# A change to a kernel

A Trainium2 kernel in Tile for eight cores. Each change is traced through the code before it is run; then its result is given, and at the end why.

## The inputs

From the reference program:

~~~python
kernel_name = 'mk_adj_preln_d2_adj_128_77babb'
~~~

The reference program's inputs, by name, type and shape, before any split over the cores:

~~~text
x: bfloat16 [8, 2048, 128]
adj: bfloat16 [2048, 2048]
L0_gnn_Theta1: bfloat16 [640, 128]
L0_gnn_bias: bfloat16 [128]
L1_gnn_w: bfloat16 [128, 128]
L1_gnn_a_src: bfloat16 [128]
L1_gnn_a_dst: bfloat16 [128]
~~~

## The kernel

This version passes the check below.

~~~python
from concourse import mybir, bass, libnrt
A = mybir.AluOpType
AF = mybir.ActivationFunctionType
BF = mybir.dt.bfloat16
F32 = mybir.dt.float32
NB = 16
EPS = 1e-5
POOL_TT = {(1, 1), (1, 2), (2, 2), (0, 3), (2, 3)}
def input_shard_spec():
    return {"x": (("core_a", "core_b", "hbm"), None, None)}
def route(arm, dst_rank):
    lg = arm.logical - arm.logical % 8 + dst_rank
    lg %= libnrt.TRN2_NUM_CORES_PER_NODE
    pd = libnrt.logical_to_physical_core_id(lg, arm.node_id_4, trn_type="TRN2")
    ps = arm.pa.phys
    pa = libnrt.PhysicalAddress.from_phys(pd)
    assert pd // 8 == ps // 8
    return pa, libnrt.get_dma_mask_from_physical(ps, pd)
def arrivals(arm, dst_rank):
    n = 0
    base = arm.logical - arm.logical % 8
    pd = libnrt.logical_to_physical_core_id((base + dst_rank) % 128, arm.node_id_4, trn_type="TRN2")
    for r in range(8):
        ps = libnrt.logical_to_physical_core_id((base + r) % 128, arm.node_id_4, trn_type="TRN2")
        n += libnrt.get_dma_mask_from_physical(ps, pd).bit_count()
    return n
def kernel(tc, ins, outs):
    nc = tc.nc
    x, adj = ins["x"], ins["adj"]
    out = outs[0]
    pid = nc.partition_id()
    def rows(ap):
        return ap.rearrange("(c p t) f -> p c t f", c=4, t=4)
    evd = nc.dram_tensor("evd", [4, 8, 128, 512], BF)
    groups = [list(range(8))]
    with tc.sbuf_pool(name="sb", bufs=1) as sb, tc.sbuf_pool(name="wk", bufs=3) as wk, \
            tc.psum_pool(name="pp", bufs=2) as pp:
        xs = sb.tile([128, NB, 128], BF, name="xs")
        a = [sb.tile([128, 2048], BF, name=f"a{k}") for k in range(NB)]
        th = sb.tile([128, 5, 128], BF, name="th")
        wext = sb.tile([128, 129], BF, name="wext")
        bias = sb.tile([1, 128], BF, name="bias")
        asd = sb.tile([128, 2, 128], BF, name="asd")
        for c in range(4):
            nc.sync.dma_start(out=xs[:, 4 * c:4 * c + 4, :], in_=rows(x[0])[:, c])
        av = rows(adj)
        for k in range(NB):
            nc.sync.dma_start(out=a[k][:], in_=av[:, k // 4, k % 4])
            if k == 2:
                nc.sync.dma_start(out=th[:], in_=ins["L0_gnn_Theta1"].rearrange("(m f) o -> f m o", m=5))
                nc.sync.dma_start(out=wext[:, 0:128], in_=ins["L1_gnn_w"][:, :])
                nc.sync.dma_start(out=bias[:], in_=ins["L0_gnn_bias"].rearrange("(a f) -> a f", a=1))
                nc.sync.dma_start(out=asd[:, 0, :], in_=ins["L1_gnn_a_src"].rearrange("(a f) -> a f", a=1).to_broadcast([128, 128]))
                nc.sync.dma_start(out=asd[:, 1, :], in_=ins["L1_gnn_a_dst"].rearrange("(a f) -> a f", a=1).to_broadcast([128, 128]))
        own = sb.tile([128, 2048], BF, name="own")
        nc.sync.dma_start(out=own[:], in_=adj.rearrange("(s t) w -> s t w", t=4)[bass.ds((pid // 4 + 2) * 128, 128), bass.ds(pid % 4, 1), :]
                          .rearrange("s a w -> s (a w)"))
        idn = sb.tile([128, 128], BF, name="idn")
        nc.gpsimd.memset(idn[:], 0.0)
        nc.gpsimd.affine_select(out=idn[:], in_=idn[:], pattern=[[-1, 128]], compare_op=A.not_equal,
                                fill=1.0, base=0, channel_multiplier=1)
        ones = sb.tile([1, 128], BF, name="ones")
        nc.gpsimd.memset(ones[:], 1.0)
        zer = sb.tile([1, 258], BF, name="zer")
        nc.gpsimd.memset(zer[:], 0.0)
        epst = sb.tile([128, 1], F32, name="epst")
        nc.gpsimd.memset(epst[:], EPS)
        def layernorm(src, dst):
            st = wk.tile([128, 4, 6], F32, name="st")
            mv = wk.tile([128, 4, 2], F32, name="mv")
            for t in range(4):
                nc.vector.bn_stats(st[:, t, :], src[:, t, :])
                nc.vector.bn_aggr(mv[:, t, :], st[:, t, :])
            rs = wk.tile([128, 4], F32, name="rs")
            nc.scalar.activation(rs[:], mv[:, :, 1], AF.Ln, bias=epst[:])
            nc.scalar.activation(rs[:], rs[:], AF.Exp, scale=-0.5)
            nm = wk.tile([128, 4], F32, name="nm")
            nc.vector.scalar_tensor_tensor(nm[:], mv[:, :, 0], -1.0, rs[:], A.mult, A.mult)
            for t in range(4):
                nc.scalar.activation(dst[:, t, :], src[:, t, :], AF.Relu, bias=nm[:, t:t + 1], scale=rs[:, t:t + 1])
        nc.scalar.preload_act_table_set("natural_log_exp_and_others")
        h0 = [sb.tile([128, 4, 128], BF, name=f"h0_{c}") for c in range(4)]
        h0T = [sb.tile([128, 8, 128], BF, name=f"h0T_{c}") for c in range(2)]
        for c in range(4):
            layernorm(xs[:, 4 * c:4 * c + 4, :], h0[c][:])
        t24 = wk.tile([128, 128], F32, name="t24")
        nc.vector.tensor_tensor(t24[:], th[:, 2, :], th[:, 4, :], A.add)
        thA = sb.tile([128, 128], BF, name="thA")
        nc.vector.tensor_tensor(thA[:], th[:, 0, :], t24[:], A.subtract)
        thB = sb.tile([128, 128], BF, name="thB")
        nc.vector.tensor_tensor(thB[:], th[:, 1, :], th[:, 3, :], A.add)
        thC = sb.tile([128, 128], BF, name="thC")
        nc.vector.tensor_scalar(thC[:], t24[:], 2.0, None, A.mult)
        wa = sb.tile([128, 2], F32, name="wa")
        for q in range(2):
            tmp = wk.tile([128, 128], F32, name="wtmp")
            nc.vector.tensor_tensor(tmp[:], wext[:, 0:128], asd[:, q, :], A.mult)
            nc.vector.reduce_sum(wa[:, q:q + 1], tmp[:], axis=mybir.AxisListType.X)
        nc.vector.tensor_copy(wext[:, 128:129], wa[:, 1:2])
        wsb = sb.tile([128, 128], BF, name="wsb")
        nc.vector.memset(wsb[:], 1.0)
        nc.vector.tensor_scalar(wsb[:], wsb[:], wa[:, 0:1], None, A.mult)
        mA = [[sb.tile([128, 4, 512], BF, name=f"mA{jc}{ic}") for ic in range(2)] for jc in range(4)]
        mB = [sb.tile([128, 8, 512], BF, name=f"mB{jc}") for jc in range(4)]
        wv = [a[k][:].rearrange("p (c q t) -> p c t q", c=4, t=4) for k in range(NB)]
        wo = own[:].rearrange("p (c q t) -> p c t q", c=4, t=4)
        p1T = [sb.tile([128, 512], BF, name=f"p1T{c}") for c in range(4)]
        p1v = [p1T[c][:].rearrange("p (q t) -> p t q", t=4) for c in range(4)]
        with tc.psum_pool(name="p1", bufs=1) as p1:
            acc = [p1.tile([128, 512], F32, name=f"acc{q}") for q in range(4)]
            for k in range(NB):
                for q in range(4):
                    nc.tensor.matmul(acc[q][:], lhsT=h0[k // 4][:, k % 4, :], rhs=a[k][:, 512 * q:512 * q + 512],
                                     start=(k == 0), stop=(k == NB - 1))
                if k < 8 and k % 2 == 1:
                    for jc in range(4):
                        pt = pp.tile([128, 4, 256], BF, name="pt")
                        for t in range(4):
                            for kk in range(2):
                                nc.tensor.transpose(pt[:, t, 128 * kk:128 * kk + 128], wv[k - 1 + kk][:, jc, t, :], idn[:])
                        i0 = 128 * ((k - 1) % 4)
                        nc.vector.tensor_scalar(mA[jc][k // 4][:, :, i0:i0 + 256], pt[:], 0.0, None, A.is_gt)
                if k in (9, 11):
                    h = (k - 9) // 2
                    pt = pp.tile([128, 8, 128], BF, name="pt")
                    for j in range(8):
                        nc.tensor.transpose(pt[:, j, :], h0[2 * h + j // 4][:, j % 4, :], idn[:])
                    nc.scalar.copy(h0T[h][:], pt[:])
            for q in range(4):
                (nc.vector.tensor_copy if q % 2 == 0 else nc.scalar.copy)(p1T[q][:], acc[q][:])
        cc_cm = tc.collective(replica_groups=groups, shared_outs=[m[:] for m in mB] + [evd[:, :, :, :]], sems=8)
        cc = cc_cm.__enter__()
        mo = [sb.tile([128, 512], BF, name=f"mo{jc}") for jc in range(4)]
        for h in range(2):
            pt = pp.tile([128, 8, 128], BF, name="pt")
            for j in range(8):
                nc.tensor.transpose(pt[:, j, :], wo[:, 2 * h + j // 4, j % 4, :], idn[:])
            for g in range(2):
                nc.vector.tensor_scalar(mo[2 * h + g][:].rearrange("p (a b) -> p a b", a=4), pt[:, 4 * g:4 * g + 4, :], 0.0, None, A.is_gt)
        Z = [sb.tile([128, 4, 128], BF, name=f"Z{c}") for c in range(4)]
        for c in range(4):
            pz = pp.tile([128, 4, 128], F32, name="pz")
            for t in range(4):
                nc.tensor.matmul(pz[:, t, :], lhsT=h0T[c // 2][:, 4 * (c % 2) + t, :], rhs=thB[:], start=True, stop=False)
                nc.tensor.matmul(pz[:, t, :], lhsT=p1v[c][:, t, :], rhs=thC[:], start=False, stop=True)
            (nc.vector.tensor_copy if c % 2 == 0 else nc.scalar.copy)(Z[c][:], pz[:])
        for jc in range(4):
            inc = cc.remote_dma_broadcast_einops(mB[jc][:], mo[jc][:], remote_sem=cc.sems[jc], repeat="R p f -> S p R f")
            cc.wait_inc(cc.sems[jc], inc, acquire=[mB[jc][:]])
        x1 = [sb.tile([128, 4, 128], F32, name=f"x1_{c}") for c in range(4)]
        hh = [sb.tile([128, 4, 129], BF, name=f"hh{c}") for c in range(4)]
        dq = [sb.tile([128, 4], F32, name=f"dq{c}") for c in range(4)]
        dv = [sb.tile([128, 4], F32, name=f"dv{c}") for c in range(4)]
        r = sb.tile([128, 4, 512], BF, name="r")
        h2T = [sb.tile([128, 4, 128], BF, name=f"h2T{c}") for c in range(4)]
        def hop2(c):
            pz = pp.tile([128, 4, 128], F32, name="pz")
            for t in range(4):
                for k in range(NB):
                    nc.tensor.matmul(pz[:, t, :], lhsT=wv[k][:, c, t, :], rhs=Z[k // 4][:, k % 4, :], start=(k == 0), stop=False)
                nc.tensor.matmul(pz[:, t, :], lhsT=h0T[c // 2][:, 4 * (c % 2) + t, :], rhs=thA[:], start=False, stop=False)
                nc.tensor.matmul(pz[:, t, :], lhsT=ones[:], rhs=bias[:], start=False, stop=True)
            return pz
        def post(c, pz):
            nc.vector.scalar_tensor_tensor(x1[c][:], pz[:], 0.0, xs[:, 4 * c:4 * c + 4, :], A.max, A.add)
            h2 = wk.tile([128, 4, 128], BF, name="h2")
            layernorm(x1[c], h2)
            pt = pp.tile([128, 8, 128], BF, name="pt")
            for t in range(4):
                nc.tensor.transpose(pt[:, t, :], h2[:, t, :], idn[:])
            nc.scalar.copy(h2T[c][:], pt[:, 0:4, :])
            ps = pp.tile([128, 512], F32, name="ps", tag="pt")
            nc.tensor.matmul(ps[:], lhsT=wsb[:], rhs=h2T[c][:].rearrange("p a b -> p (a b)"), start=True, stop=True)
            nc.scalar.activation(r[:, c, :], ps[:], AF.Exp, scale=0.8)
            for hf in range(2):
                ph = pp.tile([128, 2, 129], F32, name="ps", tag="pt")
                for t in range(2):
                    nc.tensor.matmul(ph[:, t, :], lhsT=h2T[c][:, 2 * hf + t, :], rhs=wext[:], start=True, stop=True)
                b0 = 2 * hf
                nc.scalar.activation(dq[c][:, b0:b0 + 2], ph[:, :, 128], AF.Exp, scale=0.8)
                nc.scalar.activation(dv[c][:, b0:b0 + 2], ph[:, :, 128], AF.Exp, scale=0.2)
                for t in range(2):
                    nc.scalar.activation(hh[c][:, b0 + t, 0:128], ph[:, t, 0:128], AF.Copy, scale=dv[c][:, b0 + t:b0 + t + 1])
                nc.vector.tensor_copy(hh[c][:, b0:b0 + 2, 128], dv[c][:, b0:b0 + 2])
        def T(jc, ic):
            if ic < 2:
                m = mA[jc][ic][:]
                tt = wk.tile([128, 4, 512], BF, name="tt", bufs=4)
                for t in range(4):
                    nc.vector.tensor_scalar(tt[:, t, :], r[:, ic, :], dq[jc][:, t:t + 1], 1.0, A.mult, A.max)
            else:
                m = mB[jc][:, 4 * (ic - 2):4 * (ic - 2) + 4, :]
                tt = wk.tile([128, 4, 512], BF, name="tt", bufs=4)
                tv = tt[:].rearrange("p i (j b) -> p i j b", j=4)
                for t in range(4):
                    nc.vector.tensor_scalar(tv[:, :, t, :], r[:, ic, :].rearrange("p (i b) -> p i b", i=4),
                                            dq[jc][:, t:t + 1], 1.0, A.mult, A.max)
            (nc.gpsimd if (jc, ic) in POOL_TT else nc.vector).tensor_tensor(m, m, tt[:], A.mult)
        def P(jc, jb, ic, ib):
            if ic < 2:
                return mA[jc][ic][:, jb, 128 * ib:128 * ib + 128]
            return mB[jc][:, 4 * (ic - 2) + ib, 128 * jb:128 * jb + 128]
        pg = {}
        def gat(ic, jcs, p2):
            if ic not in pg:
                pg[ic] = [p2.tile([128, 2, 129], F32, name=f"pg{ic}_{h}", tag=f"pg{ic % 2}_{h}") for h in range(2)]
                for h in range(2):
                    nc.tensor.matmul(pg[ic][h][:].rearrange("p a b -> p (a b)"), lhsT=zer[:, 0:128], rhs=zer[:],
                                     start=True, stop=False, skip_group_check=True)
            for jc in jcs:
                for jb in range(4):
                    for t in range(4):
                        nc.tensor.matmul(pg[ic][t // 2][:, t % 2, :], lhsT=P(jc, jb, ic, t), rhs=hh[jc][:, jb, :],
                                         start=False, stop=(jc == 3 and jb == 3), skip_group_check=True)
        res = {}
        def fin(ic):
            res[ic] = wk.tile([128, 4, 128], BF, name="res", bufs=4)
            for h in range(2):
                rc = wk.tile([128, 2], F32, name="rc")
                nc.vector.reciprocal(rc[:], pg[ic][h][:, :, 128])
                for t in range(2):
                    nc.vector.scalar_tensor_tensor(res[ic][:, 2 * h + t, :], pg[ic][h][:, t, 0:128], rc[:, t:t + 1],
                                                   x1[ic][:, 2 * h + t, :], A.mult, A.add)
        ov = out[:, :, :].rearrange("r (c p t) f -> c r p (t f)", c=4, t=4)
        def send(ics):
            for arm in tc.SwitchCoreId([mybir.EngineType.Pool], n=256):
                pa, mask = route(arm, 0)
                for ic in ics:
                    cc.remote_dma(evd[ic, arm.logical % 8], res[ic][:].rearrange("p a b -> p (a b)"),
                                  remote_sem=cc.sems[4 + ic], pid=pa.pnc, routing_id=pa.rid, dma_engine_mask=mask)
                if arm.logical % 8 == 0:
                    for ic in ics:
                        cc.wait_inc(cc.sems[4 + ic], arrivals(arm, 0), acquire=[evd[ic]])
            for ic in ics:
                nc.sync.dma_start(out=ov[ic], in_=evd[ic], cond=pid == 0)
        with tc.psum_pool(name="p2", bufs=1) as p2:
            z0 = hop2(0)
            z1 = hop2(1)
            post(0, z0)
            z2 = hop2(2)
            post(1, z1)
            T(0, 0)
            z3 = hop2(3)
            post(2, z2)
            for jc, ic in [(1, 0), (1, 1), (0, 1)]:
                T(jc, ic)
            post(3, z3)
            for jc, ic in [(2, 0), (2, 1), (1, 2), (0, 2), (2, 2)]:
                T(jc, ic)
            gat(0, [0, 1, 2], p2)
            for jc, ic in [(3, 0), (3, 1), (3, 2)]:
                T(jc, ic)
            gat(1, [0, 1, 2], p2)
            gat(0, [3], p2)
            fin(0)
            for jc, ic in [(0, 3), (1, 3), (2, 3), (3, 3)]:
                T(jc, ic)
            gat(1, [3], p2)
            fin(1)
            gat(2, [0, 1, 2, 3], p2)
            fin(2)
            gat(3, [0, 1, 2, 3], p2)
            fin(3)
            send([0, 1])
            send([2, 3])
        cc_cm.__exit__(None, None, None)
~~~

## The check

Each version is built for the chip and then run in the instruction-level simulator with its race detector on. The run must end, and the outputs must be finite and agree with the reference within bounds. A version can fail by a data race, a semaphore race, a deadlock, NaN or inf, wrong values, a read of memory that it has not written, or a refusal by the build. The simulator fills memory that was never written with NaN and refuses most reads of bytes that still belong to an earlier tile. Tile gives a tile its slot at its first write; tiles of one tag take their slots in the order in which the code first writes them, while other ready work may be reordered; a deadlock over slots is found when the kernel is built.

## Change 1, to the kernel above

~~~diff
--- before.py
+++ after.py
@@ -5,7 +5,6 @@
 F32 = mybir.dt.float32
 NB = 16
 EPS = 1e-5
-POOL_TT = {(1, 1), (1, 2), (2, 2), (0, 3), (2, 3)}
 def input_shard_spec():
     return {"x": (("core_a", "core_b", "hbm"), None, None)}
 def route(arm, dst_rank):
@@ -39,17 +38,23 @@
         a = [sb.tile([128, 2048], BF, name=f"a{k}") for k in range(NB)]
         th = sb.tile([128, 5, 128], BF, name="th")
         wext = sb.tile([128, 129], BF, name="wext")
-        bias = sb.tile([1, 128], BF, name="bias")
+        bias = sb.tile([128, 128], BF, name="bias")
+        nc.vector.memset(bias[:], 0.0)
+        zer = sb.tile([128, 512], BF, name="zer")
+        nc.vector.memset(zer[:], 0.0)
+        one0 = sb.tile([128, 128], BF, name="one0")
+        nc.vector.memset(one0[:], 0.0)
+        nc.vector.memset(one0[0:1, :], 1.0)
         asd = sb.tile([128, 2, 128], BF, name="asd")
         for c in range(4):
             nc.sync.dma_start(out=xs[:, 4 * c:4 * c + 4, :], in_=rows(x[0])[:, c])
         av = rows(adj)
         for k in range(NB):
             nc.sync.dma_start(out=a[k][:], in_=av[:, k // 4, k % 4])
-            if k == 2:
+            if k == 11:
                 nc.sync.dma_start(out=th[:], in_=ins["L0_gnn_Theta1"].rearrange("(m f) o -> f m o", m=5))
                 nc.sync.dma_start(out=wext[:, 0:128], in_=ins["L1_gnn_w"][:, :])
-                nc.sync.dma_start(out=bias[:], in_=ins["L0_gnn_bias"].rearrange("(a f) -> a f", a=1))
+                nc.sync.dma_start(out=bias[0:1, :], in_=ins["L0_gnn_bias"].rearrange("(a f) -> a f", a=1))
                 nc.sync.dma_start(out=asd[:, 0, :], in_=ins["L1_gnn_a_src"].rearrange("(a f) -> a f", a=1).to_broadcast([128, 128]))
                 nc.sync.dma_start(out=asd[:, 1, :], in_=ins["L1_gnn_a_dst"].rearrange("(a f) -> a f", a=1).to_broadcast([128, 128]))
         own = sb.tile([128, 2048], BF, name="own")
@@ -59,13 +64,9 @@
         nc.gpsimd.memset(idn[:], 0.0)
         nc.gpsimd.affine_select(out=idn[:], in_=idn[:], pattern=[[-1, 128]], compare_op=A.not_equal,
                                 fill=1.0, base=0, channel_multiplier=1)
-        ones = sb.tile([1, 128], BF, name="ones")
-        nc.gpsimd.memset(ones[:], 1.0)
-        zer = sb.tile([1, 258], BF, name="zer")
-        nc.gpsimd.memset(zer[:], 0.0)
         epst = sb.tile([128, 1], F32, name="epst")
         nc.gpsimd.memset(epst[:], EPS)
-        def layernorm(src, dst):
+        def layernorm(src, dst, nd):
             st = wk.tile([128, 4, 6], F32, name="st")
             mv = wk.tile([128, 4, 2], F32, name="mv")
             for t in range(4):
@@ -74,15 +75,22 @@
             rs = wk.tile([128, 4], F32, name="rs")
             nc.scalar.activation(rs[:], mv[:, :, 1], AF.Ln, bias=epst[:])
             nc.scalar.activation(rs[:], rs[:], AF.Exp, scale=-0.5)
-            nm = wk.tile([128, 4], F32, name="nm")
-            nc.vector.scalar_tensor_tensor(nm[:], mv[:, :, 0], -1.0, rs[:], A.mult, A.mult)
-            for t in range(4):
+            if nd < 4:
+                nm = wk.tile([128, 4], F32, name="nm")
+                nc.vector.scalar_tensor_tensor(nm[:], mv[:, :, 0], -1.0, rs[:], A.mult, A.mult)
+            if nd:
+                tmp = wk.tile([128, 4, 128], BF, name="lnt")
+                for t in range(nd):
+                    nc.vector.tensor_scalar(tmp[:, t, :], src[:, t, :], mv[:, t, 0:1], rs[:, t:t + 1], A.subtract, A.mult)
+                nc.vector.tensor_scalar(dst[:, 0:nd, :], tmp[:, 0:nd, :], 0.0, None, A.max)
+            for t in range(nd, 4):
                 nc.scalar.activation(dst[:, t, :], src[:, t, :], AF.Relu, bias=nm[:, t:t + 1], scale=rs[:, t:t + 1])
         nc.scalar.preload_act_table_set("natural_log_exp_and_others")
         h0 = [sb.tile([128, 4, 128], BF, name=f"h0_{c}") for c in range(4)]
         h0T = [sb.tile([128, 8, 128], BF, name=f"h0T_{c}") for c in range(2)]
-        for c in range(4):
-            layernorm(xs[:, 4 * c:4 * c + 4, :], h0[c][:])
+        with tc.manual_schedule(engines={mybir.EngineType.Activation}):
+            for c in range(4):
+                layernorm(xs[:, 4 * c:4 * c + 4, :], h0[c][:], 4 if c == 0 else 2)
         t24 = wk.tile([128, 128], F32, name="t24")
         nc.vector.tensor_tensor(t24[:], th[:, 2, :], th[:, 4, :], A.add)
         thA = sb.tile([128, 128], BF, name="thA")
@@ -108,6 +116,8 @@
         p1v = [p1T[c][:].rearrange("p (q t) -> p t q", t=4) for c in range(4)]
         with tc.psum_pool(name="p1", bufs=1) as p1:
             acc = [p1.tile([128, 512], F32, name=f"acc{q}") for q in range(4)]
+            for w in range(10):
+                nc.tensor.matmul(acc[w % 4][:], lhsT=zer[:, 0:128], rhs=zer[:], start=True, stop=True)
             for k in range(NB):
                 for q in range(4):
                     nc.tensor.matmul(acc[q][:], lhsT=h0[k // 4][:, k % 4, :], rhs=a[k][:, 512 * q:512 * q + 512],
@@ -137,7 +147,7 @@
                 nc.tensor.transpose(pt[:, j, :], wo[:, 2 * h + j // 4, j % 4, :], idn[:])
             for g in range(2):
                 nc.vector.tensor_scalar(mo[2 * h + g][:].rearrange("p (a b) -> p a b", a=4), pt[:, 4 * g:4 * g + 4, :], 0.0, None, A.is_gt)
-        Z = [sb.tile([128, 4, 128], BF, name=f"Z{c}") for c in range(4)]
+        Z = h0
         for c in range(4):
             pz = pp.tile([128, 4, 128], F32, name="pz")
             for t in range(4):
@@ -151,24 +161,24 @@
         hh = [sb.tile([128, 4, 129], BF, name=f"hh{c}") for c in range(4)]
         dq = [sb.tile([128, 4], F32, name=f"dq{c}") for c in range(4)]
         dv = [sb.tile([128, 4], F32, name=f"dv{c}") for c in range(4)]
-        r = sb.tile([128, 4, 512], BF, name="r")
-        h2T = [sb.tile([128, 4, 128], BF, name=f"h2T{c}") for c in range(4)]
+        r = own[:].rearrange("p (a b) -> p a b", a=4)
+        h2T = [p1T[c][:].rearrange("p (a b) -> p a b", a=4) for c in range(4)]
         def hop2(c):
             pz = pp.tile([128, 4, 128], F32, name="pz")
             for t in range(4):
                 for k in range(NB):
                     nc.tensor.matmul(pz[:, t, :], lhsT=wv[k][:, c, t, :], rhs=Z[k // 4][:, k % 4, :], start=(k == 0), stop=False)
                 nc.tensor.matmul(pz[:, t, :], lhsT=h0T[c // 2][:, 4 * (c % 2) + t, :], rhs=thA[:], start=False, stop=False)
-                nc.tensor.matmul(pz[:, t, :], lhsT=ones[:], rhs=bias[:], start=False, stop=True)
+                nc.tensor.matmul(pz[:, t, :], lhsT=one0[:], rhs=bias[:], start=False, stop=True)
             return pz
         def post(c, pz):
             nc.vector.scalar_tensor_tensor(x1[c][:], pz[:], 0.0, xs[:, 4 * c:4 * c + 4, :], A.max, A.add)
             h2 = wk.tile([128, 4, 128], BF, name="h2")
-            layernorm(x1[c], h2)
+            layernorm(x1[c], h2, 2)
             pt = pp.tile([128, 8, 128], BF, name="pt")
             for t in range(4):
                 nc.tensor.transpose(pt[:, t, :], h2[:, t, :], idn[:])
-            nc.scalar.copy(h2T[c][:], pt[:, 0:4, :])
+            nc.vector.tensor_copy(h2T[c][:], pt[:, 0:4, :])
             ps = pp.tile([128, 512], F32, name="ps", tag="pt")
             nc.tensor.matmul(ps[:], lhsT=wsb[:], rhs=h2T[c][:].rearrange("p a b -> p (a b)"), start=True, stop=True)
             nc.scalar.activation(r[:, c, :], ps[:], AF.Exp, scale=0.8)
@@ -182,20 +192,19 @@
                 for t in range(2):
                     nc.scalar.activation(hh[c][:, b0 + t, 0:128], ph[:, t, 0:128], AF.Copy, scale=dv[c][:, b0 + t:b0 + t + 1])
                 nc.vector.tensor_copy(hh[c][:, b0:b0 + 2, 128], dv[c][:, b0:b0 + 2])
-        def T(jc, ic):
-            if ic < 2:
-                m = mA[jc][ic][:]
-                tt = wk.tile([128, 4, 512], BF, name="tt", bufs=4)
-                for t in range(4):
-                    nc.vector.tensor_scalar(tt[:, t, :], r[:, ic, :], dq[jc][:, t:t + 1], 1.0, A.mult, A.max)
-            else:
-                m = mB[jc][:, 4 * (ic - 2):4 * (ic - 2) + 4, :]
-                tt = wk.tile([128, 4, 512], BF, name="tt", bufs=4)
-                tv = tt[:].rearrange("p i (j b) -> p i j b", j=4)
-                for t in range(4):
-                    nc.vector.tensor_scalar(tv[:, :, t, :], r[:, ic, :].rearrange("p (i b) -> p i b", i=4),
-                                            dq[jc][:, t:t + 1], 1.0, A.mult, A.max)
-            (nc.gpsimd if (jc, ic) in POOL_TT else nc.vector).tensor_tensor(m, m, tt[:], A.mult)
+        def T(jc, ics, pool=()):
+            tt = wk.tile([128, 4, 1024], BF, name="tt")[:, :, 0:512 * len(ics)]
+            rr = r[:, ics[0]:ics[-1] + 1, :].rearrange("p a b -> p (a b)")
+            for t in range(4):
+                nc.vector.tensor_scalar(tt[:, t, :], rr, dq[jc][:, t:t + 1], 1.0, A.mult, A.max)
+            for n, ic in enumerate(ics):
+                w = tt[:, :, 512 * n:512 * n + 512]
+                if ic < 2:
+                    m = mA[jc][ic][:]
+                else:
+                    m = mB[jc][:, 4 * (ic - 2):4 * (ic - 2) + 4, :].rearrange("p i (j b) -> p i j b", j=4)
+                    w = w.rearrange("p j (i b) -> p i j b", i=4)
+                (nc.gpsimd if ic in pool else nc.vector).tensor_tensor(m, m, w, A.mult)
         def P(jc, jb, ic, ib):
             if ic < 2:
                 return mA[jc][ic][:, jb, 128 * ib:128 * ib + 128]
@@ -203,9 +212,10 @@
         pg = {}
         def gat(ic, jcs, p2):
             if ic not in pg:
-                pg[ic] = [p2.tile([128, 2, 129], F32, name=f"pg{ic}_{h}", tag=f"pg{ic % 2}_{h}") for h in range(2)]
+                pool, tag = [(p2, "pg0"), (p2, "pg1"), (pp, "pz"), (pp, "pt")][ic]
+                pg[ic] = [pool.tile([128, 2, 129], F32, name=f"pg{ic}_{h}", tag=tag) for h in range(2)]
                 for h in range(2):
-                    nc.tensor.matmul(pg[ic][h][:].rearrange("p a b -> p (a b)"), lhsT=zer[:, 0:128], rhs=zer[:],
+                    nc.tensor.matmul(pg[ic][h][:].rearrange("p a b -> p (a b)"), lhsT=zer[:, 0:128], rhs=zer[:, 0:258],
                                      start=True, stop=False, skip_group_check=True)
             for jc in jcs:
                 for jb in range(4):
@@ -233,34 +243,34 @@
                         cc.wait_inc(cc.sems[4 + ic], arrivals(arm, 0), acquire=[evd[ic]])
             for ic in ics:
                 nc.sync.dma_start(out=ov[ic], in_=evd[ic], cond=pid == 0)
-        with tc.psum_pool(name="p2", bufs=1) as p2:
-            z0 = hop2(0)
-            z1 = hop2(1)
-            post(0, z0)
-            z2 = hop2(2)
-            post(1, z1)
-            T(0, 0)
-            z3 = hop2(3)
-            post(2, z2)
-            for jc, ic in [(1, 0), (1, 1), (0, 1)]:
-                T(jc, ic)
-            post(3, z3)
-            for jc, ic in [(2, 0), (2, 1), (1, 2), (0, 2), (2, 2)]:
-                T(jc, ic)
-            gat(0, [0, 1, 2], p2)
-            for jc, ic in [(3, 0), (3, 1), (3, 2)]:
-                T(jc, ic)
-            gat(1, [0, 1, 2], p2)
+        with tc.psum_pool(name="p2", bufs=2) as p2:
+            post(0, hop2(0))
+            post(1, hop2(1))
+            post(2, hop2(2))
+            post(3, hop2(3))
+            T(0, [0])
+            T(1, [0, 1], pool=[1])
+            T(0, [1])
+            T(2, [0, 1], pool=[1])
+            T(1, [2], pool=[2])
+            T(0, [2])
+            T(2, [2])
+            for ic in range(3):
+                gat(ic, [0, 1, 2], p2)
+            T(3, [0, 1], pool=[1])
             gat(0, [3], p2)
             fin(0)
-            for jc, ic in [(0, 3), (1, 3), (2, 3), (3, 3)]:
-                T(jc, ic)
+            send([0])
+            T(3, [2, 3])
+            gat(2, [3], p2)
+            fin(2)
             gat(1, [3], p2)
             fin(1)
-            gat(2, [0, 1, 2, 3], p2)
-            fin(2)
+            send([1])
+            send([2])
+            for jc in range(3):
+                T(jc, [3])
             gat(3, [0, 1, 2, 3], p2)
             fin(3)
-            send([0, 1])
-            send([2, 3])
+            send([3])
         cc_cm.__exit__(None, None, None)
~~~

### Trace

1. Hunks in order.
- `POOL_TT` goes; `T` gets a `pool` argument.
- `bias` and `one0` become 128-partition tiles, `zer` is [128,512]; Vector fills all three. `ones` and the old `zer` go.
- Parameter loads move from k==2 to k==11; the bias load targets `bias[0:1, :]`.
- `layernorm` gains `nd`: `nd` blocks on Vector through the new tag `lnt`, the rest on Scalar. The first four calls sit in `manual_schedule` for Activation.
- Ten zero matmuls go into `acc`.
- `Z` aliases `h0`, `r` aliases `own`, `h2T` aliases `p1T`.
- The `h2T` evacuation moves from Scalar to Vector.
- `T` handles one or two ic, with `tt` [128,4,1024] and 3 bufs.
- `pg` takes tags pg0, pg1 (p2, now bufs=2), pz and pt (pp).
- The tail is reordered, with four sends of one ic each.

2. Constants. Is every byte of the K=128 operands written? `memset(bias[:], 0.0)` covers 128 rows, then the DMA overwrites row 0; `one0` is zeroed, then row 0 is set to 1. one0.T @ bias gives 1·bias[0,:] plus 127 zero terms, the old product. The overlapping writes go to tracked tiles, so Tile orders DMA after memset. `zer` is zero throughout; `zer[:, 0:258]` matches the 2·129 columns. Closed.

3. Later parameter loads. `t24`, `thA`, `wa` and `wsb` read `th`, `wext` and `asd` after the loads in the code. Those loads wait on no computed result, so lateness creates no cycle.

4. `layernorm`. For c=0, nd=4: `nm` is not created, and `range(4, 4)` never names it. Vector computes (src-mean)*rs per t, both pointer scalars F32 and so of one dtype, as the Trainium skill's Vector scalar section requires; then max with 0 into `dst[:, 0:4, :]`. For nd=2, t=0,1 come from Vector, and t=2,3 from Scalar with bias -mean·rs and scale rs. All four blocks are written with the same formula. In `post`, `x1[c]` and `h2` are tiles and the slices are valid.

5. Could fixing the Activation order deadlock? The order is Ln, Exp, then the Relus, for c=0,1,2,3. Exp waits on Ln, and Relu on `nm` from Vector, which waits on that Exp. `rs` has 3 slots; c=3 waits for c=0's readers, which need only c=0's Exp. Every edge points backward. The definition of `manual_schedule` is not printed.

6. Warm-up matmuls. w=0 writes acc[0], w=4 acc[0] again, w=9 acc[1]; each [128,512] F32 output fills exactly one bank. Then k=0 uses start=True, which clears the bits and overwrites. These matmuls' PSUM writes land in issue order (the Trainium skill's PSUM page), and no sum inherits anything.

7. `Z = h0`. Does anything read h0 after Z[0] is written? h0 readers are the k=0..15 matmuls and the transposes at k=9 and 11. Z's inputs are h0T, p1T, thB and thC. p1T copies follow the k=15 matmuls. `hop2` reads Z only. Tile orders each write after the earlier reads because the tile is the same.

8. `r` on `own`: the last reads of own are the eight transposes for h=1 into `pt`; r[:,0,:] is written in post(0), later. `h2T[c]` on `p1T[c]`: p1v[c] is read for Z[c], and hop2(0) already needs all four Z. Shapes: 2048 = 4·512 and 512 = 4·128. Writes follow reads on tracked tiles. Vector copies `pt[:, 0:4, :]`, which the four transposes wrote; one PSUM input, SBUF output, legal.

9. Space. Removed: Z 4096, r 4096, h2T 4096 = 12288 bytes per partition. Added: tt 3·8192 - 4·4096 = 8192, lnt 3·1024 = 3072, zer about 508. bias and one0 cost what the one-partition tiles cost, because bytes are reserved on all partitions. Net is about -516, below a size that fitted. PSUM: pp 2 tags·2 = 4 banks, p1 4, then p2 2 tags·2 = 4. Eight at most.

10. `T`, layout. For ic=2 in T(3,[2,3]): tt[p,t,512n+128i+b] = max(r[ic,128i+b]·dq[t],1). w after `"p j (i b) -> p i j b"` at (i,j,b) is tt[p,j,512n+128i+b]; m at (i,j,b) is mB[p,4(ic-2)+i,128j+b]. Both mean output block i, source block j, as `P` reads. n=0 gives ic 2, n=1 gives ic 3. w has three free dims (128,4), (1024,4), (1,128), which fit the three 3-D patterns the Trainium skill names for tensor_tensor. Both SBUF inputs start at partition 0. GpSimd touches only SBUF.

11. Is each (jc,ic) scaled exactly once before use? ic0: T(0,[0]), T(1,[0,1]), T(2,[0,1]), T(3,[0,1]). ic1: the same pairs plus T(0,[1]). ic2: 1, 0, 2, then T(3,[2,3]). ic3: T(3,[2,3]), then jc 0, 1, 2. Sixteen in all. `gat(ic,[0,1,2])` for ic 0..2 follows jc 0..2; each [3] follows T(3,..); gat(3) follows the loop.

12. `pg` slots. pg0_0 and pg0_1 take the two pg0 slots; pg1 likewise. pg2 takes both pz slots after z2 and z3, whose reader is post's first Vector instruction. pg3 takes both pt slots after the last `ph` tiles, read within post(3). No later pz or pt tile is requested, so holding them blocks nothing. Each bank holds one accumulation: a start=True zero matmul, then start=False adds, so no other group clears its bits. fin(2) precedes fin(1), which is harmless: separate banks and four res slots.

13. Sends. On core 0, Pool waits in send([0]) for `arrivals(arm, 0)` on sems[4]. Senders need res[0], built from mA only, and nothing from core 0's later work. For send([2]), senders need mB, hence core 0's broadcasts, coded far earlier. No Pool tensor_tensor is coded after send([0]): T(3,[2,3]) and T(jc,[3]) pass no pool. Each of sems 4..7 gets one send per core and one wait; splitting [0,1] changes no count. The copy out of evd[ic] follows that ic's acquire, and other arrivals hit other evd rows. No cross-core cycle appears.

14. Weighing. No certain fault was found. The riskiest accesses are the aliased tiles, closed by the last readers in steps 7 and 8, and the early blocking send on core 0, closed by `T(3, [2, 3])` having no pool work. Residual doubt lies in `manual_schedule` and the four Switch blocks, whose definitions are not printed. The forecast is a pass.

Verdict before the run: it passes the check (chance of passing: 83 in 100).

### Result

The version passed the check.

## Why change 1 passed

A near version was refused by the build:

~~~text
ValueError: Not enough space for pool "wk" with 49.65625 kb per partition, max_allocated=0 in MemoryType.SB. There was 26.625 kb per partition left
Pool allocated at kernel.py:49
~~~

From that version to this one:

~~~diff
--- before.py
+++ after.py
@@ -148,5 +148,5 @@
             for g in range(2):
                 nc.vector.tensor_scalar(mo[2 * h + g][:].rearrange("p (a b) -> p a b", a=4), pt[:, 4 * g:4 * g + 4, :], 0.0, None, A.is_gt)
-        Z = [sb.tile([128, 4, 128], BF, name=f"Z{c}") for c in range(4)]
+        Z = h0
         for c in range(4):
             pz = pp.tile([128, 4, 128], F32, name="pz")
@@ -162,6 +162,6 @@
         dq = [sb.tile([128, 4], F32, name=f"dq{c}") for c in range(4)]
         dv = [sb.tile([128, 4], F32, name=f"dv{c}") for c in range(4)]
-        r = sb.tile([128, 4, 512], BF, name="r")
-        h2T = [sb.tile([128, 4, 128], BF, name=f"h2T{c}") for c in range(4)]
+        r = own[:].rearrange("p (a b) -> p a b", a=4)
+        h2T = [p1T[c][:].rearrange("p (a b) -> p a b", a=4) for c in range(4)]
         def hop2(c):
             pz = pp.tile([128, 4, 128], F32, name="pz")
@@ -194,5 +194,5 @@
                 nc.vector.tensor_copy(hh[c][:, b0:b0 + 2, 128], dv[c][:, b0:b0 + 2])
         def T(jc, ics, pool=()):
-            tt = wk.tile([128, 4, 512 * len(ics)], BF, name="tt", tag=f"tt{len(ics)}")
+            tt = wk.tile([128, 4, 1024], BF, name="tt")[:, :, 0:512 * len(ics)]
             rr = r[:, ics[0]:ics[-1] + 1, :].rearrange("p a b -> p (a b)")
             for t in range(4):
~~~

The tightest place is SBUF space. Pool `wk` is charged for every tag at full size.

In the refused version, `tag=f"tt{len(ics)}"` makes two tags: 3·4096 + 3·8192 = 36864 bytes. The other `wk` tags, with small tiles counted at 32 bytes, come to 13984. The sum, 50848 bytes, is exactly the 49.65625 kb of the message, against 26.625 kb left.

Two groups of lines close the gap. `wk.tile([128, 4, 1024], BF, name="tt")[:, :, 0:512 * len(ics)]` leaves one tag, so `wk` needs 38560 bytes (37.65625 kb). `Z = h0`, `r = own[:]...` and `h2T = [p1T[c][:]...` each drop 4096 bytes from `sb`, which lifts the room to 38.625 kb. The margin is 992 bytes. Either group alone would still be refused (not run). The deciding rule is the per-tag slot rule of Tile, and the message confirms the numbers.

The aliases keep the values right because the old contents are finished with: `own` is last read by the transposes for `mo`, `p1T` by the `Z` matmuls, and `h0` by the `acc` matmuls and the `h0T` transposes. All use the same tracked tiles, so Tile orders the new writes after those reads.

On a chip. No chip run of this version is shown, and a pass in the simulator leaves that open.

The trace in hindsight. Step 9 decided it: 12288 bytes removed against 11264 added in `wk` and about 508 in `sb`. With the 32-byte padding the net is -544, which agrees with the 992-byte margin.

Step 13 is false: "Pool waits in send([0])". `cc.wait_inc` by default executes nothing and holds no engine; later accesses to `evd[ic]` wait. Step 14 repeats it as "early blocking send", so the absence of Pool work in `T(3, [2, 3])` closes nothing. Step 13 also says res[0] is "built from mA only", but `fin` adds `x1` and `gat` reads `hh`.

Steps 5 and 14 left `manual_schedule` open as unprinted; the result settles that it neither deadlocks nor is refused here.

To carry over. When a change enlarges a rotating tile, or gives it a tag per shape, multiply each tag's largest size by its `bufs` and sum the pool; where old tiles are reused to pay for it, find each one's last reader.
